# A change to a kernel

A Trainium2 kernel in raw Bass. Each change is traced through the code before it is run; then its result is given, and at the end why.

## The inputs

From the reference program:

~~~python
kernel_name = 'mk_vit_tower_d1_tok_img1024_r4_acc035'
~~~

The reference program's inputs, by name, type and shape:

~~~text
x: float32 [64, 3, 96, 96]
L0_tok_W1: float32 [768, 256]
L0_tok_b1: float32 [256]
L0_tok_W2: float32 [256, 256]
L0_tok_b2: float32 [256]
L0_attn_q_w: float32 [256, 256]
L0_attn_q_b: float32 [256]
L0_attn_k_w: float32 [256, 256]
L0_attn_k_b: float32 [256]
L0_attn_v_w: float32 [256, 256]
L0_attn_v_b: float32 [256]
L0_attn_o_w: float32 [256, 256]
L0_attn_o_b: float32 [256]
L0_ffn_task_ids: int32 [4]
L0_ffn_gw1: float32 [256, 512]
L0_ffn_gb1: float32 [512]
L0_ffn_gw2: float32 [512, 8]
L0_ffn_gb2: float32 [8]
L0_ffn_We1: float32 [8, 256, 512]
L0_ffn_be1: float32 [8, 512]
L0_ffn_We2: float32 [8, 512, 256]
L0_ffn_be2: float32 [8, 256]
L0_ffn_Ws1: float32 [256, 512]
L0_ffn_bs1: float32 [512]
L0_ffn_Ws2: float32 [512, 256]
L0_ffn_bs2: float32 [256]
~~~

## The kernel

This version passes the check below. Parts that the changes do not touch are left out, as marked.

~~~python
import concourse.bass as bass
from concourse import mybir
from contextlib import ExitStack
F32 = mybir.dt.float32
BF16 = mybir.dt.bfloat16
I32 = mybir.dt.int32
U32 = mybir.dt.uint32
ALU = mybir.AluOpType
ACT = mybir.ActivationFunctionType
AX = mybir.AxisListType
ds = bass.ds
P = 128
IMAGES, SEQ = 64, 36
D = 256
CD = D // P
KP = 768 // P
H, DH = 16, 16
HC = H // CD
HID = 512
CH = HID // P
E = 8
T = IMAGES * SEQ
NG = 3 * SEQ
GROUPS = -(-IMAGES // 3)
NL = T - (GROUPS - 1) * NG
ROW = D + 2
REGION = T + P
DUMMY = E * REGION
TILES = 2 * T // P + E - 1
EPS = 1e-5
QUART = 4
C_ID = 0
C_MASK = C_ID + P
C_HEAD = C_MASK + NG
C_TRI = C_HEAD + HC
C_IOTA = C_TRI + P
C_BASE = C_IOTA + E
C_LT = C_BASE + E
C_J = C_LT + E * E
C_TOK = C_J + TILES * E
C_PADT = C_TOK + GROUPS
C_VALID = C_PADT + 1
C_N = C_VALID + 1
CHOOSE = 4
ROUTE = 17
VGAP = P - DH
class Group:
    def __init__(self, turns, turn, r, count):
        self.turns, self.turn, self.r = turns, turn, r
        self.g = turn * turns + r
        self.par = r % 2
        known = isinstance(self.g, int)
        self.exists = not known or 0 <= self.g < count
        self.n = NL if known and self.g == GROUPS - 1 else NG
    def is_number(self, g):
        return isinstance(self.g, int) and self.g == g
    def use(self, slots):
        return self.turn * (self.turns // slots) + self.r // slots + 1
def wait(engine, semaphore, value):
    if isinstance(value, int) and value <= 0:
        return
    engine.wait_ge(semaphore, value)
def wait_alone(engine, semaphore, value):
    if isinstance(value, int) and value <= 0:
        return
    engine.wait_ge(semaphore, value)
    if not isinstance(value, int):
        engine.nop(nofuse=True)
def pipeline(engine, step, depth, count=GROUPS, turns=2):
    start = -(-(depth + 2) // turns) * turns
    stop = (count - 1) // turns * turns
    def run(turn, u):
        step(lambda s: Group(turns, turn + (u - s) // turns, (u - s) % turns, count))
    for t in range(start):
        run(t // turns, t % turns)
    with engine.Fori(start // turns, stop // turns) as turn:
        for u in range(turns):
            run(turn, u)
    for t in range(stop, count + depth):
        run(t // turns, t % turns)
def spread(ap, shape):
    return ap.unsqueeze(1).broadcast_to(shape)
def spread_in(ap, shape):
    return ap.unsqueeze(2).broadcast_to(shape)
def vit_kernel(nc, a):
    ctx = ExitStack()
    with ctx:
        def sb(name, shape, dt=F32):
            return ctx.enter_context(nc.sbuf_tensor(name, shape, dt))
        def sem(name):
            return ctx.enter_context(nc.semaphore(name))
        const = sb("const", [P, C_N])
# ... lines 93 to 109 left out
        gb1c, bs1c = cols[:, 3 * CD:3 * CD + CH], cols[:, 3 * CD + CH:3 * CD + 2 * CH]
        gb2c = cols[0:E, 3 * CD + 2 * CH:]
        rows = sb("rows", [P, 4 * D])
        b2r, vbr, obr, bs2r = (rows[:, i * D:(i + 1) * D] for i in range(4))
        we1 = sb("we1", [P, E * CD * HID])
        resid = sb("resid", [P, GROUPS * D])
        routed = sb("routed", [P, GROUPS * D])
        xn2t_all = sb("xn2t_all", [P, CD, T])
        expo = sb("expo", [P, 1])
        warm = sb("warm", [P, 1])
        arena = sb("arena", [P, E * CH * D + E * HID + E * D])
        we2 = arena[:, 0:E * CH * D]
        be1r = arena[:, E * CH * D:E * CH * D + E * HID]
# ... lines 123 to 136 left out
        def pair(*shape):
            return [piece(*shape), piece(*shape)]
# ... lines 139 to 160 left out
        xn2 = sb("xn2", [P, D])
        gh = [wqk[:, i, 0:CH * NG].rearrange("p (c n) -> p c n", c=CH) for i in range(2)]
        logit_t = [sb(f"logit_t{i}", [E, NG]) for i in range(2)]
        at_ = [E * CH * D]
        def batch(*shape):
            n = GROUPS
            for d in shape:
                n *= d
            v = arena[:, at_[0]:at_[0] + n]
            at_[0] += n
            if len(shape) == 1:
                return v.rearrange("p (g e) -> p g e", g=GROUPS)
            return v.rearrange("p (g k e) -> p g k e", g=GROUPS, k=shape[0])
        logit, order = sb("logit", [P, E]), sb("order", [P, E])
        whose = sb("whose", [P, E], U32)
        top, chosen = batch(E), batch(E)
        before = [batch(E) for i in range(2)]
        place_of, num, den = batch(E), batch(E), batch(E)
        topf, hot, hot_place = batch(2), batch(2, E), batch(2, E)
        gsum = batch(1)
        assert at_[0] <= E * CH * D + E * HID
        slot_f = sb("slot_f", [P, GROUPS * 2])
        gates = sb("gates", [P, GROUPS, 2])
        count_all = sb("count_all", [P, E])
        slot_i = [sb(f"slot_i{i}", [P, 2], U32) for i in range(2)]
        sent = [[sb(f"sent{k}{i}", [P, ROW]) for i in range(2)] for k in range(2)]
        pad = sb("pad", [P, ROW])
        tf = tokw[0:1, 0:8 * E + 5 * TILES * E]
        counts, ntile, start_t, end_t = (tf[:, i * E:(i + 1) * E] for i in range(4))
        wt = tf[:, 4 * E:5 * E]
        tb = [tf[:, 8 * E + i * TILES * E:8 * E + (i + 1) * TILES * E].rearrange("p (j e) -> p j e", e=E)
              for i in range(5)]
# ... lines 193 to 195 left out
        lt_tmp = sb("lt_tmp", [1, E * E])
        left = [0]
        def late(*shape):
            n = shape[0] * (shape[1] if len(shape) > 1 else 1)
            v = routed[:, left[0]:left[0] + n]
            left[0] += n
            assert left[0] <= GROUPS * D
            return v if len(shape) == 1 else v.rearrange("p (c n) -> p c n", c=shape[0])
        xe = [late(ROW) for i in range(4)]
        xe_t = [late(CD, P) for i in range(2)]
        epre = late(HID)
        ehid = [late(HID) for i in range(2)]
        ehid_t = [late(CH, P) for i in range(2)]
        ey = late(D)
        eout = [late(D) for i in range(2)]
        etok = [sb(f"etok{i}", [P, 1], U32) for i in range(4)]
        egate = [sb(f"egate{i}", [P, 1]) for i in range(4)]
        bank = [ctx.enter_context(nc.psum_tensor(f"bank{i}", [P, 512], F32)) for i in range(8)]
        def view(b, c, n):
            return bank[b][:, 0:c * NG].rearrange("p (c n) -> p c n", n=NG)[:, :, 0:n]
        S = {name: sem(name) for name in """
            const_in w1_in w2_in wqk_in wv_in wo_in cols_in rows_in gw1_in gw2_in ws1_in ws2_in we1_in late_in
            patch0_in patch1_in prep_dve prep_steps v_zeroed pool_steps
            emb_done pre_done tanh_done silu_done tok_done ln1_stat ln1_rstd ln1_done base_done t1_done xnt_ready
            qk_done v_done q_ready k_ready km_ready v_ready score_done smax_done diff_done exp_done pt_done
            probt_ready pv_done rsum_done rt_done rt_ready attt_ready o_done x1_done ln2_stat ln2_rstd ln2_done
            t3_done xn2t_ready routed_ready
            gh_done gelu_done logit_done logit_out logitt_done choose route htanh_done rank_done
            scatter0 scatter1 sent_steps sent_ready totals_done table_steps tabled pad_set pads_in padacc_in
            sh_done shgelu_done so_done acc_ready acc_in
            xe0_in xe1_in xe2_in xe3_in xet_done xet_ready meta_done eh_done epre_done egelu_done eht_done eht_ready
            ey_done eyb_done eout_ready ey_steps added out_done
        """.split()}
        block = ctx.enter_context(nc.Block())
        @block.sync
        def _(sp):
            def load(dst, src, s, n=16):
                sp.dma_start(dst, src).then_inc(S[s], 16)
            load(w1, a["w1"], "w1_in")
            def load_patch(G):
                if not G.exists:
                    return
                wait(sp, S["emb_done"], G.g - 1)
                if G.n == NG:
                    src = a["patch"][ds(G.g * P, P), :]
                else:
                    src = a["patch_last"]
                dst = patch[G.par][:, :, 0:G.n]
                sp.dma_start(dst, src.rearrange("p (k n) -> p k n", k=KP)).then_inc(S[f"patch{G.par}_in"], 16)
            load_patch(Group(2, 0, 0, GROUPS))
            load(cols[:], a["cols"], "cols_in")
# ... lines 247 to 253 left out
            def step(at):
                G = at(0)
                if isinstance(G.g, int) and G.g < 2:
                    return
                load_patch(G)
# ... lines 259 to 263 left out
            load(we1[:], a["we1"], "we1_in")
            sp.wait_ge(S["pv_done"], GROUPS)
            sp.wait_ge(S["rt_done"], GROUPS)
            load(we2, a["we2"], "late_in")
            sp.wait_ge(S["pad_set"], 1)
            sp.dma_start(a["slots"][DUMMY:DUMMY + P, :], pad[:]).then_inc(S["pads_in"], 16)
            sp.dma_start(a["acc"][T:T + P, :], pad[:, 0:D]).then_inc(S["acc_in"], 16)
            sp.wait_ge(S["tabled"], 1)
            for e in range(E):
                c = sp.value_load(count_i[0:1, e:e + 1], min_val=0, max_val=T)
                sp.dma_start(a["slots"][ds(c + e * REGION, P), :], pad[:]).then_inc(S["pads_in"], 16)
            sp.wait_ge(S["tabled"], 1)
            sp.wait_ge(S["sent_ready"], 1)
            load(be1r, a["be1"].broadcast_to([P, E * HID]), "late_in")
            load(be2r, a["be2"].broadcast_to([P, E * D]), "late_in")
            sp.wait_ge(S["pads_in"], 16 * (E + 1))
            sp.wait_ge(S["scatter0"], 16 * 2 * (GROUPS // 2))
            sp.wait_ge(S["scatter1"], 16 * 2 * (GROUPS // 2))
            def tile_load(j, u):
                r = sp.value_load(table[0:1, ds(j, 1)], min_val=0, max_val=DUMMY)
                wait(sp, S["xet_done"], j - 3)
                wait(sp, S["meta_done"], j - 3)
                sp.dma_start(xe[u], a["slots"][ds(r, P), :]).then_inc(S[f"xe{u}_in"], 16)
            for j in range(4):
                tile_load(j, j)
# ... lines 289 to 291 left out
            for j in range(TILES // 4 * 4, TILES):
                tile_load(j, j % 4)
            sp.wait_ge(S["added"], 16 * TILES)
        @block.tensor
        def _(pe):
            mm = nc.tensor.matmul
            def embed(G):
                n = G.n
                if G.is_number(0):
                    pe.wait_ge(S["w1_in"], 16)
                pe.wait_ge(S[f"patch{G.par}_in"], 16 * G.use(2))
                wait(pe, S["rt_ready"], G.g - 1)
                for m in range(CD):
# ... lines 305 to 318 left out
            def norm1_t(G):
                n = G.n
                if G.is_number(0):
                    pe.wait_ge(S["const_in"], 16)
                pe.wait_ge(S["ln1_done"], G.g + 1)
                for c in range(CD):
                    last = nc.tensor.transpose(bank[4][:, c * NG:c * NG + n], xn[0:n, c * P:(c + 1) * P],
                                               ident[0:n, 0:n])
                last.then_inc(S["t1_done"], 1)
            def project_qk(b, first, n):
                for c in range(CD):
                    m = first + c
                    for k in range(CD):
                        last = mm(bank[b][:, c * NG:c * NG + n], wqk[:, k, m * P:(m + 1) * P], xn_t[:, k, 0:n],
                                  start=k == 0, stop=k == CD - 1)
                last.then_inc(S["qk_done"], 1)
            def qkv(new, mid):
                G = new
                n = G.n
                if G.is_number(0):
                    for s in "wqk_in wv_in".split():
                        pe.wait_ge(S[s], 16)
                pe.wait_ge(S["xnt_ready"], G.g + 1)
                wait(pe, S["k_ready"], G.g)
                wait(pe, S["xn2t_ready"], G.g - 1)
                project_qk(6, CD, n)
                if mid.exists:
                    sums_t(mid)
                for k in range(CD):
                    last = mm(bank[5][0:n, 0:D], xn_t[:, k, 0:n], wv[:, k, :], start=k == 0, stop=k == CD - 1)
                last.then_inc(S["v_done"], 1)
                wait(pe, S["probt_ready"], G.g * 4)
                project_qk(0, 0, n)
# ... lines 352 to 362 left out
            def probs_t(G, j):
                n = G.n
                pe.wait_ge(S["exp_done"], G.g * 4 + j + 1)
                for i in range(QUART):
                    last = nc.tensor.transpose(bank[j][0:n, i * NG:i * NG + n], prob[0:n, j * QUART + i, 0:n],
                                               ident[0:n, 0:n])
                last.then_inc(S["pt_done"], 1)
            def values(G, j):
                n = G.n
                pe.wait_ge(S["v_ready"], G.g + 1)
                wait(pe, S["attt_ready"], G.g)
                c = j * QUART // HC
                pe.wait_ge(S["probt_ready"], G.g * 4 + j + 1)
                for h in range(j * QUART, (j + 1) * QUART):
                    at = VGAP + h * P - DH * (h % HC)
                    last = mm(bank[7][:, c * NG:c * NG + n], v_wide[G.par][0:n, at:at + P], prob_t[0:n, h, 0:n],
                              start=h % HC == 0, stop=h % HC == HC - 1)
                if h == H - 1:
                    last.then_inc(S["pv_done"], 1)
# ... lines 382 to 402 left out
            def norm2_t(G):
                n = G.n
                pe.wait_ge(S["ln2_done"], G.g + 1)
                for c in range(CD):
                    last = nc.tensor.transpose(bank[6][:, c * NG:c * NG + n], xn2[0:n, c * P:(c + 1) * P],
                                               ident[0:n, 0:n])
                last.then_inc(S["t3_done"], 1)
            def step_a(at):
# ... lines 411 to 419 left out
                if mid.exists:
                    probs_t(mid, 0)
                    probs_t(mid, 1)
                    probs_t(mid, 2)
                    values(mid, 0)
                    probs_t(mid, 3)
                    values(mid, 1)
                if new.exists:
                    norm1_t(new)
                if old.exists:
                    norm2_t(old)
                if mid.exists:
                    values(mid, 2)
                    values(mid, 3)
                if new.exists:
                    qkv(new, mid)
                elif mid.exists:
                    sums_t(mid)
            pipeline(pe, step_a, 2)
            def route_hidden(G):
                n = G.n
                wait(pe, S["gelu_done"], G.g - 1)
                for m in range(CH):
                    for k in range(CD):
                        last = mm(bank[G.par][:, m * NG:m * NG + n], gw1[:, k, m * P:(m + 1) * P],
                                  xn2t_all[:, k, ds(G.g * NG, n)], start=k == 0, stop=k == CD - 1)
                last.then_inc(S["gh_done"], 1)
            def route_logits(G):
                n = G.n
                pe.wait_ge(S["gelu_done"], G.g + 1)
                wait(pe, S["logit_out"], G.g - 1)
                for c in range(CH):
                    last = mm(bank[2 + G.par][0:E, 0:n], gw2[:, c, :], gh[G.par][:, c, 0:n], start=c == 0,
                              stop=c == CH - 1)
                last.then_inc(S["logit_done"], 1)
            def logits_t(G):
                n = G.n
                wait(pe, S["choose"], (G.g - 2) * CHOOSE + 1)
                wait_alone(pe, S["logit_out"], G.g + 1)
                nc.tensor.transpose(bank[4 + G.par][0:n, 0:E], logit_t[G.par][:, 0:n], ident[0:E, 0:E]).then_inc(
                    S["logitt_done"], 1)
            def step_b(at):
                new, mid, old = at(0), at(1), at(2)
                if new.exists:
                    route_hidden(new)
                if mid.exists:
                    route_logits(mid)
                if old.exists:
                    logits_t(old)
            pe.wait_ge(S["gw1_in"], 16)
            pe.wait_ge(S["gw2_in"], 16)
            pe.wait_ge(S["xn2t_ready"], GROUPS)
            pe.wait_ge(S["probt_ready"], 4 * GROUPS)
            pipeline(pe, step_b, 2)
            def rank():
                pe.wait_ge(S["route"], 11)
                ranks = bank[6][0:NG, 0:GROUPS * E]
                mm(ranks, tri[0:NG, 0:NG], chosen[0:NG].rearrange("p g e -> p (g e)"), start=True, stop=False)
                mm(ranks, ones[0:NG, 0:NG], before[1][0:NG].rearrange("p g e -> p (g e)"), start=False,
                   stop=True).then_inc(S["rank_done"], 1)
                mm(bank[7][0:1, 0:E], ones[0:NG, 0:1], count_all[0:NG, :], start=True, stop=True).then_inc(
                    S["totals_done"], 1)
            def shared_hidden(G):
                n = G.n
                wait(pe, S["shgelu_done"], G.g - 1)
                for m in range(CH):
                    for k in range(CD):
                        last = mm(bank[G.par][:, m * NG:m * NG + n], ws1[:, k, m * P:(m + 1) * P],
                                  xn2t_all[:, k, ds(G.g * NG, n)], start=k == 0, stop=k == CD - 1)
                last.then_inc(S["sh_done"], 1)
            def shared_out(G):
                n = G.n
                if G.is_number(0):
                    pe.wait_ge(S["choose"], CHOOSE * GROUPS)
                pe.wait_ge(S["shgelu_done"], G.g + 1)
                wait(pe, S["acc_ready"], G.g - 1)
# ... lines 496 to 498 left out
                last.then_inc(S["so_done"], 1)
            def step_c(at):
                if at(0).exists:
                    shared_hidden(at(0))
                if at(1).exists:
                    shared_out(at(1))
                if at(0).is_number(2):
                    rank()
# ... lines 507 to 509 left out
            pipeline(pe, step_c, 1)
            pe.wait_ge(S["tabled"], 1)
            pe.wait_ge(S["we1_in"], 16)
            pe.wait_ge(S["late_in"], 48)
            pe.wait_ge(S["shgelu_done"], GROUPS)
            pe.wait_ge(S["acc_ready"], GROUPS)
            def expert_of(G):
                return pe.value_load(table[0:1, ds(G.g + TILES, 1)], min_val=0, max_val=E - 1)
            def rows_t(G):
                u4 = G.r
                wait(pe, S["xet_ready"], G.g - 1)
                pe.wait_ge(S[f"xe{u4}_in"], 16 * G.use(4))
                for c in range(CD):
                    last = nc.tensor.transpose(bank[G.par][:, c * P:(c + 1) * P], xe[u4][:, c * P:(c + 1) * P],
                                               ident[:, :])
                last.then_inc(S["xet_done"], 1)
# ... lines 526 to 533 left out
            def hidden_t(G):
                pe.wait_ge(S["egelu_done"], G.g + 1)
                wait(pe, S["eht_ready"], G.g - 1)
                for c in range(CH):
                    last = nc.tensor.transpose(bank[4 + G.par][:, c * P:(c + 1) * P], ehid[G.par][:, c * P:(c + 1) * P],
                                               ident[:, :])
                last.then_inc(S["eht_done"], 1)
# ... lines 541 to 559 left out
        def _(act):
            def act_tanh(G):
                wait(act, S["silu_done"], G.g)
                act.wait_ge(S["pre_done"], G.g + 1)
                nc.scalar.activation(tanh_h[:, :, 0:G.n], pre[:, :, 0:G.n], ACT.Tanh, scale=0.5).then_inc(
                    S["tanh_done"], 1)
            def act_rt(G):
                act.wait_ge(S["rt_done"], G.g + 1)
                nc.scalar.copy(rsum_t[:, :, 0:G.n], view(4, 2 * CD, G.n)[:, CD:, :]).then_inc(S["rt_ready"], 1)
            def act_exp(G, j):
                n = G.n
                act.wait_ge(S["diff_done"], G.g * 4 + j + 1)
                wait(act, S["pt_done"], (G.g - 1) * 4 + j + 1)
                wait(act, S["rsum_done"], (G.g - 1) * 3 + 1)
                nc.scalar.activation(prob[0:n, j * QUART:(j + 1) * QUART, 0:n], diff[j % 2][0:n, :, 0:n], ACT.Exp,
                                     scale=DH ** -0.5).then_inc(S["exp_done"], 1)
            def act_probt(G, j):
                n = G.n
                act.wait_ge(S["pt_done"], G.g * 4 + j + 1)
                wait(act, S["pv_done"], G.g)
                nc.scalar.copy(prob_t[0:n, j * QUART:(j + 1) * QUART, 0:n], view(j, QUART, n)[0:n]).then_inc(
                    S["probt_ready"], 1)
            def act_xnt(G):
                act.wait_ge(S["t1_done"], G.g + 1)
                nc.scalar.copy(xn_t[:, :, 0:G.n], view(4, CD, G.n)).then_inc(S["xnt_ready"], 1)
            def act_xn2t(G):
                act.wait_ge(S["t3_done"], G.g + 1)
                nc.scalar.copy(xn2t_all[:, :, ds(G.g * NG, G.n)], view(6, CD, G.n)).then_inc(S["xn2t_ready"], 1)
            def act_qk(G, i, dst, b):
                n = G.n
                act.wait_ge(S["qk_done"], G.g * 2 + i + 1)
                for c in range(CD):
                    m = (1 - i) * CD + c
# ... lines 593 to 595 left out
            def step_a(at):
# ... lines 597 to 612 left out
                if new.exists:
                    wait(act, S["km_ready"], new.g * CD)
                    act_qk(new, 0, k_t, 6)
                if mid.exists:
                    act_rt(mid)
                if new.exists:
                    act_qk(new, 1, q_t[new.par], 0)
            act.wait_ge(S["cols_in"], 16)
            nc.scalar.activation(warm[:], cols[:, 0:1], ACT.Tanh)
            pipeline(act, step_a, 2)
            def act_gelu(G):
                n = G.n
                act.wait_ge(S["gh_done"], G.g + 1)
                wait(act, S["logit_done"], G.g - 1)
                for m in range(CH):
                    last = nc.scalar.activation(gh[G.par][:, m, 0:n], bank[G.par][:, m * NG:m * NG + n], ACT.Gelu,
                                                bias=gb1c[:, m:m + 1])
                last.then_inc(S["gelu_done"], 1)
            def step_b(at):
                if at(0).exists:
                    act_gelu(at(0))
            pipeline(act, step_b, 2)
            act.wait_ge(S["route"], 10)
            nc.scalar.activation(num[0:NG], num[0:NG], ACT.Tanh, scale=0.5).then_inc(S["htanh_done"], 1)
            def act_shared(G):
                n = G.n
                act.wait_ge(S["sh_done"], G.g + 1)
                act.wait_ge(S["logit_done"], GROUPS)
                wait(act, S["so_done"], G.g - 1)
                for m in range(CH):
                    last = nc.scalar.activation(gh[G.par][:, m, 0:n], bank[G.par][:, m * NG:m * NG + n],
                                                ACT.Gelu_apprx_tanh, bias=bs1c[:, m:m + 1])
                last.then_inc(S["shgelu_done"], 1)
            def acc_store(G):
                act.wait_ge(S["acc_ready"], G.g + 1)
                act.dma_start(a["acc"][ds(G.g * NG, G.n), :], resid[0:G.n, ds(G.g * D, D)]).then_inc(S["acc_in"], 16)
            def step_c(at):
                if at(0).exists:
                    act_shared(at(0))
                if at(2).exists:
                    acc_store(at(2))
            pipeline(act, step_c, 2)
            def act_rows(G):
                act.wait_ge(S["xet_done"], G.g + 1)
                nc.scalar.copy(xe_t[G.par][:, :, :], bank[G.par][:, 0:D].rearrange("p (c n) -> p c n", c=CD)).then_inc(
                    S["xet_ready"], 1)
            def act_egelu(G):
                act.wait_ge(S["epre_done"], G.g + 1)
                wait(act, S["eht_done"], G.g - 1)
                nc.scalar.activation(ehid[G.par][:, :], epre[:, :], ACT.Gelu_apprx_tanh).then_inc(S["egelu_done"], 1)
            def step_d(at):
                if at(0).exists:
                    act_rows(at(0))
                if at(1).exists:
                    act_egelu(at(1))
            pipeline(act, step_d, 3, TILES, 4)
        @block.vector
        def _(dve):
            V = nc.vector
# ... lines 672 to 685 left out
            def dve_silu(G):
                n = G.n
                dve.wait_ge(S["tanh_done"], G.g + 1)
                wait(dve, S["tok_done"], G.g)
                V.scalar_tensor_tensor(out=silu[:, :, 0:n], in0=tanh_h[:, :, 0:n], scalar=1.0, in1=pre[:, :, 0:n],
                                       op0=ALU.add, op1=ALU.mult).then_inc(S["silu_done"], 1)
            def largest(G, j):
                n = G.n
                dve.wait_ge(S["score_done"], G.g * 4 + j + 1)
                wait(dve, S["diff_done"], (G.g - 1) * 4 + j + 1)
                V.reduce_max(smax[0:n, j * QUART:(j + 1) * QUART], view(j, QUART, n)[0:n], AX.X).then_inc(
                    S["smax_done"], 1)
            def below(G, j):
                n = G.n
                dve.wait_ge(S["smax_done"], G.g * 4 + j + 1)
                wait(dve, S["exp_done"], G.g * 4 + j - 1)
                V.tensor_tensor(diff[j % 2][0:n, :, 0:n], view(j, QUART, n)[0:n],
                                spread_in(smax[0:n, j * QUART:(j + 1) * QUART], [n, QUART, n]),
                                ALU.subtract).then_inc(S["diff_done"], 1)
            def dve_token(G):
                n = G.n
# ... lines 707 to 713 left out
            def dve_norm1(G):
                n = G.n
                dve.wait_ge(S["ln1_rstd"], G.g * 2 + 2)
                wait(dve, S["t1_done"], G.g)
                V.tensor_scalar(xn[0:n, :], tok[0:n, :], mv[0:n, 0, 0:1], rstd[0:n, 0, :], ALU.subtract,
                                ALU.mult).then_inc(S["ln1_done"], 1)
            def dve_residual(G):
                n = G.n
# ... lines 722 to 729 left out
            def dve_norm2(G):
                n = G.n
                dve.wait_ge(S["ln2_rstd"], G.g * 2 + 2)
                wait(dve, S["t3_done"], G.g)
                wait(dve, S["routed_ready"], G.g)
                V.tensor_scalar(xn2[0:n, :], resid[0:n, ds(G.g * D, D)], mv[0:n, 1, 0:1], rstd[0:n, 1, :],
                                ALU.subtract, ALU.mult).then_inc(S["ln2_done"], 1)
            def dve_sums(G):
                n = G.n
# ... lines 739 to 746 left out
            def dve_attention(G):
                n = G.n
                dve.wait_ge(S["pv_done"], G.g + 1)
                dve.wait_ge(S["rt_ready"], G.g + 1)
                wait(dve, S["o_done"], G.g)
                V.tensor_tensor(att_t[:, :, 0:n], view(7, CD, n), rsum_t[:, :, 0:n], ALU.mult).then_inc(
                    S["attt_ready"], 1)
            def dve_values(G):
                n = G.n
                dve.wait_ge(S["v_done"], G.g + 1)
                dst = v_wide[G.par][0:n, VGAP:].rearrange("p (h d) -> p h d", d=P)[:, :, 0:DH]
                V.tensor_tensor(dst, bank[5][0:n, 0:D].rearrange("p (h d) -> p h d", d=DH),
                                vbr[0:n, :].rearrange("p (h d) -> p h d", d=DH), ALU.add).then_inc(S["v_ready"], 1)
# ... lines 760 to 793 left out
            def dve_logits(G):
                wait(dve, S["logitt_done"], G.g - 1)
                dve.wait_ge(S["logit_done"], G.g + 1)
                V.tensor_scalar(logit_t[G.par][:, 0:G.n], bank[2 + G.par][0:E, 0:G.n], gb2c, None, ALU.add).then_inc(
                    S["logit_out"], 1)
            def choose(G):
                n = G.n
                r = S["choose"]
                dve.wait_ge(S["logitt_done"], G.g + 1)
                V.tensor_copy(logit[0:n, :], bank[4 + G.par][0:n, 0:E]).then_inc(r, 1)
                wait_alone(dve, r, G.g * CHOOSE + 1)
                V.max(order[0:n, :], logit[0:n, :]).then_inc(r, 1)
                wait_alone(dve, r, G.g * CHOOSE + 2)
                V.max_index(whose[0:n, :], order[0:n, :], logit[0:n, :]).then_inc(r, 1)
                V.tensor_copy(of_group(top, E, G), order[0:n, :])
                dve.wait_ge(r, G.g * CHOOSE + 3)
                V.tensor_copy(of_group(topf, 2, G), whose[0:n, 0:2]).then_inc(r, 1)
            def of_group(x, width, G):
                return x[0:G.n].rearrange("p g e -> p (g e)")[:, ds(G.g * width, width)]
            def step_b(at):
                if at(1).exists:
                    dve_logits(at(1))
                if at(2).exists:
                    choose(at(2))
            dve.wait_ge(S["pv_done"], GROUPS)
            V.memset(top[:, GROUPS - 1, :], 0.0)
            V.memset(topf[:, GROUPS - 1, :], 0.0).then_inc(S["prep_dve"], 1)
            dve.wait_ge(S["prep_dve"], 2)
            pipeline(dve, step_b, 2)
            def dve_shared(G):
                n = G.n
                r = resid[0:n, ds(G.g * D, D)]
                dve.wait_ge(S["so_done"], G.g + 1)
                V.tensor_tensor(r, bank[4 + G.par][0:n, 0:D], r, ALU.add).then_inc(S["acc_ready"], 1)
            rt = S["route"]
            nth = [0]
            def after(instruction):
                nth[0] += 1
                instruction.then_inc(rt, 1)
                dve.wait_ge(rt, nth[0])
            dve.wait_ge(S["choose"], CHOOSE * GROUPS)
            a2 = lambda x: x[0:NG]
            four = [NG, GROUPS, 2, E]
# ... lines 837 to 841 left out
            V.memset(before[0][:, 0:1, :], 0.0)
            after(V.tensor_copy(a2(before[0])[:, 1:, :], a2(chosen)[:, 0:GROUPS - 1, :]))
            for i in range(5):
                old, new, by = a2(before[i % 2]), a2(before[(i + 1) % 2]), 1 << i
                V.tensor_copy(new[:, 0:by, :], old[:, 0:by, :])
                after(V.tensor_tensor(new[:, by:, :], old[:, by:, :], old[:, 0:GROUPS - by, :], ALU.add))
            after(V.tensor_tensor(a2(num), a2(top), a2(top)[:, :, 0:1].broadcast_to([NG, GROUPS, E]), ALU.subtract))
            after(V.tensor_tensor(count_all[0:NG, :], a2(before[1])[:, GROUPS - 1, :], a2(chosen)[:, GROUPS - 1, :],
                                  ALU.add))
            dve.wait_ge(S["htanh_done"], 1)
            after(V.tensor_scalar(a2(den), a2(num), -1.0, 1.0, ALU.mult, ALU.add))
            after(V.reciprocal(a2(den), a2(den)))
            after(V.scalar_tensor_tensor(out=a2(num).rearrange("p g e -> p (g e)"),
                                         in0=a2(num).rearrange("p g e -> p (g e)"), scalar=1.0,
                                         in1=a2(den).rearrange("p g e -> p (g e)"), op0=ALU.add, op1=ALU.mult))
            after(V.reduce_sum(a2(gsum).rearrange("p g e -> p (g e)"), a2(num), AX.X))
            after(V.reciprocal(a2(gsum), a2(gsum)))
            after(V.tensor_tensor(gates[0:NG], a2(num)[:, :, 0:2], a2(gsum).broadcast_to([NG, GROUPS, 2]), ALU.mult))
            assert nth[0] == ROUTE, nth[0]
            dve.wait_ge(S["routed_ready"], GROUPS)
            dve.wait_ge(S["pool_steps"], GROUPS)
            for g in range(2):
                dve_shared(Group(2, 0, g, GROUPS))
            dve.wait_ge(S["rank_done"], 1)
            after(V.tensor_tensor(a2(place_of), bank[6][0:NG, 0:GROUPS * E].rearrange("p (g e) -> p g e", e=E),
                                  spread(const[0:NG, C_BASE:C_BASE + E], [NG, GROUPS, E]), ALU.add))
            after(V.tensor_tensor(a2(hot_place), a2(hot), a2(place_of).unsqueeze(2).broadcast_to(four), ALU.mult))
            after(V.reduce_sum(slot_f[0:NG, :], a2(hot_place).rearrange("p g k e -> p (g k) e"), AX.X))
            st = S["table_steps"]
            done = [0]
            def then(instruction):
                done[0] += 1
                instruction.then_inc(st, 1)
                dve.wait_ge(st, done[0])
            def by_expert(x):
                return spread(x, [1, TILES, E])
            def table_first():
                dve.wait_ge(S["totals_done"], 1)
                then(V.tensor_copy(counts, bank[7][0:1, 0:E]))
                then(V.tensor_copy(count_i[:, 0:E], counts))
# ... lines 882 to 892 left out
            def table_rest():
                jv = const[0:1, C_J:C_J + TILES * E].rearrange("p (j e) -> p j e", e=E)
                then(V.tensor_tensor(tb[0], jv, by_expert(start_t), ALU.is_ge))
                then(V.tensor_tensor(tb[1], jv, by_expert(end_t), ALU.is_lt))
                then(V.tensor_tensor(tb[0], tb[0], tb[1], ALU.mult))
                then(V.scalar_tensor_tensor(out=tb[2], in0=jv, scalar=float(P), in1=by_expert(wt), op0=ALU.mult,
                                            op1=ALU.add))
            def table_sums():
                then(V.tensor_tensor(tb[3], tb[0], tb[2], ALU.mult))
                then(V.tensor_tensor(tb[4], tb[0], by_expert(const[0:1, C_IOTA:C_IOTA + E]), ALU.mult))
                then(V.reduce_sum(table_f[:, 0:TILES], tb[3], AX.X))
                then(V.reduce_sum(table_f[:, TILES:2 * TILES], tb[4], AX.X))
            def table_idle():
                then(V.reduce_sum(table_f[:, 2 * TILES:], tb[0], AX.X))
                then(V.tensor_scalar(table_f[:, 2 * TILES:], table_f[:, 2 * TILES:], -float(DUMMY), float(DUMMY),
                                     ALU.mult, ALU.add))
                then(V.tensor_tensor(table_f[:, 0:TILES], table_f[:, 0:TILES], table_f[:, 2 * TILES:], ALU.add))
                V.tensor_copy(table[:, :], table_f[:, 0:2 * TILES]).then_inc(S["tabled"], 1)
            def build(G):
                n = G.n
                st = S["sent_steps"]
                wait(dve, S[f"scatter{G.par}"], (G.use(2) - 1) * 32)
                for k in range(2):
                    out = sent[k][G.par]
                    V.tensor_copy(out[0:n, 0:D], routed[0:n, ds(G.g * D, D)])
                    V.tensor_copy(out[0:n, D:D + 1], const[0:n, ds(G.g + C_TOK, 1)])
                    V.tensor_copy(out[0:n, D + 1:D + 2],
                                  gates[0:n].rearrange("p g k -> p (g k)")[:, ds(G.g * 2 + k, 1)])
                V.tensor_copy(slot_i[G.par][0:n, :], slot_f[0:n, ds(G.g * 2, 2)]).then_inc(S["sent_ready"], 1)
            def step_c(at):
                if at(1).exists and not (at(1).is_number(0) or at(1).is_number(1)):
                    dve_shared(at(1))
                if at(0).exists:
                    build(at(0))
                for g, table_part in enumerate((table_first, table_rest, table_sums, table_idle)):
                    if at(0).is_number(g + 2):
                        table_part()
            pipeline(dve, step_c, 3)
            def expert_of(G):
                return dve.value_load(table[0:1, ds(G.g + TILES, 1)], min_val=0, max_val=E - 1)
            def dve_epre(G):
                e = expert_of(G)
                dve.wait_ge(S["eh_done"], G.g + 1)
                wait(dve, S["egelu_done"], G.g)
                V.tensor_tensor(epre[:, :], bank[2 + G.par][:, :], be1r[:, ds(e * HID, HID)], ALU.add).then_inc(
                    S["epre_done"], 1)
            def dve_eht(G):
                dve.wait_ge(S["eht_done"], G.g + 1)
                V.tensor_copy(ehid_t[G.par][:, :, :],
                              bank[4 + G.par][:, :].rearrange("p (c n) -> p c n", c=CH)).then_inc(S["eht_ready"], 1)
            def dve_meta(G):
                dve.wait_ge(S[f"xe{G.r}_in"], 16 * G.use(4))
                wait(dve, S["added"], (G.g - 3) * 16)
                V.tensor_copy(etok[G.r][:, :], xe[G.r][:, D:D + 1])
                V.tensor_copy(egate[G.r][:, :], xe[G.r][:, D + 1:D + 2]).then_inc(S["meta_done"], 1)
            def dve_ey(G):
                e = expert_of(G)
                dve.wait_ge(S["ey_done"], G.g + 1)
                dve.wait_ge(S["meta_done"], G.g + 1)
                V.tensor_tensor(ey[:, :], bank[6 + G.par][:, 0:D], be2r[:, ds(e * D, D)], ALU.add).then_inc(
                    S["ey_steps"], 1)
                wait(dve, S["added"], (G.g - 1) * 16)
                dve.wait_ge(S["ey_steps"], G.g * 2 + 1)
                V.tensor_scalar(eout[G.par][:, :], ey[:, :], egate[G.r][:, :], None, ALU.mult).then_inc(
                    S["ey_steps"], 1)
            def step_d(at):
                if at(3).exists:
                    dve_eht(at(3))
                if at(1).exists:
                    dve_epre(at(1))
                    dve_meta(at(1))
                if at(3).exists:
                    dve_ey(at(3))
            dve.wait_ge(S["late_in"], 48)
            pipeline(dve, step_d, 3, TILES, 4)
        @block.gpsimd
        def _(pool):
            G_ = nc.gpsimd
            G_.memset(expo[:], -0.5)
            G_.memset(v_wide[0], 0.0)
            G_.memset(v_wide[1], 0.0).then_inc(S["v_zeroed"], 1)
            G_.memset(pad[:], 0.0).then_inc(S["prep_steps"], 1)
            pool.wait_ge(S["const_in"], 16)
            pool.wait_ge(S["prep_steps"], 1)
            G_.tensor_copy(pad[:, D:D + 1], const[:, C_PADT:C_PADT + 1]).then_inc(S["pad_set"], 1)
            pool.wait_ge(S["rows_in"], 16)
            def pool_rstd(G, i, stat_sem, steps, rstd_sem):
                n = G.n
                wait_alone(pool, S[stat_sem], (G.g + 1) * steps)
                G_.tensor_scalar(rstd[0:n, i, :], mv[0:n, i, 1:2], EPS, None, ALU.add).then_inc(S[rstd_sem], 1)
                pool.wait_ge(S[rstd_sem], G.g * 2 + 1)
                G_.tensor_tensor(rstd[0:n, i, :], rstd[0:n, i, :], expo[0:n, :], ALU.pow).then_inc(S[rstd_sem], 1)
            def pool_base(G):
                n = G.n
                G_.tensor_tensor(resid[0:n, ds(G.g * D, D)], tok[0:n, :], obr[0:n, :], ALU.add).then_inc(
                    S["base_done"], 1)
            def pool_keep(G):
                n = G.n
                r = resid[0:n, ds(G.g * D, D)]
                wait_alone(pool, S["ln2_done"], G.g + 1)
                G_.tensor_copy(routed[0:n, ds(G.g * D, D)], xn2[0:n, :]).then_inc(S["routed_ready"], 1)
                G_.tensor_tensor(r, r, bs2r[0:n, :], ALU.add).then_inc(S["pool_steps"], 1)
            def pool_keys(G):
                n = G.n
                pool.wait_ge(S["k_ready"], G.g + 1)
                for c in range(CD):
                    last = G_.tensor_tensor(km[G.par][:, c * HC:(c + 1) * HC, 0:n],
                                            spread(k_t[:, c, 0:n], [P, HC, n]),
                                            spread_in(const[:, C_HEAD:C_HEAD + HC], [P, HC, n]), ALU.mult)
                    last.then_inc(S["km_ready"], 1)
            def step_a(at):
# ... lines 1004 to 1011 left out
                    pool_keep(old)
                if new.exists:
                    pool_keys(new)
            pipeline(pool, step_a, 2)
            def send(G):
                n = G.n
                wait_alone(pool, S["sent_ready"], G.g + 1)
                for k in range(2):
                    G_.indirect_dma_start(
                        out=a["slots"], out_offset=bass.IndirectOffsetOnAxis(ap=slot_i[G.par][0:n, k:k + 1], axis=0),
                        in_=sent[k][G.par][0:n, :], in_offset=None).then_inc(S[f"scatter{G.par}"], 16)
            def step_c(at):
                if at(0).exists:
                    send(at(0))
            pipeline(pool, step_c, 1)
            def add_rows(G):
                pool.wait_ge(S["ey_steps"], (G.g + 1) * 2)
                wait_alone(pool, S["added"], G.g * 16)
                G_.indirect_dma_start(
                    out=a["acc"], out_offset=bass.IndirectOffsetOnAxis(ap=etok[G.r][:, 0:1], axis=0),
                    in_=eout[G.par][:, :], in_offset=None, compute_op=ALU.add).then_inc(S["added"], 16)
            def step_d(at):
                if at(3).exists:
                    add_rows(at(3))
            pool.wait_ge(S["acc_in"], 16 * (GROUPS + 1))
            pipeline(pool, step_d, 3, TILES, 4)
            pool.wait_ge(S["added"], 16 * TILES)
def constants():
    import numpy as np
# ... lines 1041 to 1057 left out
def kernel(**inputs):
# ... lines 1059 to 1062 left out
    C, G, PS = 3, 6, 16
    def chunks(w):
        return np.ascontiguousarray(w.reshape(-1, P, w.shape[-1]).transpose(1, 0, 2))
# ... lines 1066 to 1092 left out
    a = {k[3:]: nc.dram_tensor(k, v.shape, F32, kind="ExternalInput").ap() for k, v in arrays.items()}
    a["slots"] = nc.dram_tensor("slots", [DUMMY + P, ROW], F32, kind="Internal").ap()
    a["acc"] = nc.dram_tensor("out_acc", [T + P, D], F32, kind="ExternalOutput").ap()
# ... lines 1096 to 1099 left out
~~~

## The check

Each version is built for the chip and then run in the instruction-level simulator with its race detector on. The run must end, and the outputs must be finite and agree with the reference within bounds. A version can fail by a data race, a semaphore race, a deadlock, NaN or inf, wrong values, a read of memory that it has not written, or a refusal by the build. The simulator fills memory that was never written with NaN and refuses most reads of bytes that still belong to an earlier tile.

## Change 1, to the kernel above

~~~diff
--- before.py
+++ after.py
@@ -23,7 +23,7 @@
 NG = 3 * SEQ
 GROUPS = -(-IMAGES // 3)
 NL = T - (GROUPS - 1) * NG
-ROW = D + 2
+ROW = D + 1 + E
 REGION = T + P
 DUMMY = E * REGION
 TILES = 2 * T // P + E - 1
@@ -41,8 +41,8 @@
 C_PADT = C_TOK + GROUPS
 C_VALID = C_PADT + 1
 C_N = C_VALID + 1
-CHOOSE = 4
-ROUTE = 17
+CHOOSE = 5
+ROUTE = 16
 VGAP = P - DH
 class Group:
     def __init__(self, turns, turn, r, count):
@@ -113,7 +113,7 @@
         b2r, vbr, obr, bs2r = (rows[:, i * D:(i + 1) * D] for i in range(4))
         we1 = sb("we1", [P, E * CD * HID])
         resid = sb("resid", [P, GROUPS * D])
-        routed = sb("routed", [P, GROUPS * D])
+        routed = sb("routed", [P, GROUPS * ROW])
         xn2t_all = sb("xn2t_all", [P, CD, T])
         expo = sb("expo", [P, 1])
         warm = sb("warm", [P, 1])
@@ -173,17 +173,16 @@
             return v.rearrange("p (g k e) -> p g k e", g=GROUPS, k=shape[0])
         logit, order = sb("logit", [P, E]), sb("order", [P, E])
         whose = sb("whose", [P, E], U32)
-        top, chosen = batch(E), batch(E)
+        chosen = batch(E)
         before = [batch(E) for i in range(2)]
         place_of, num, den = batch(E), batch(E), batch(E)
         topf, hot, hot_place = batch(2), batch(2, E), batch(2, E)
         gsum = batch(1)
         assert at_[0] <= E * CH * D + E * HID
         slot_f = sb("slot_f", [P, GROUPS * 2])
-        gates = sb("gates", [P, GROUPS, 2])
+        slot_i = sb("slot_i", [P, GROUPS * 2], U32)
+        slot_now = [sb(f"slot_now{i}", [P, 2], U32) for i in range(2)]
         count_all = sb("count_all", [P, E])
-        slot_i = [sb(f"slot_i{i}", [P, 2], U32) for i in range(2)]
-        sent = [[sb(f"sent{k}{i}", [P, ROW]) for i in range(2)] for k in range(2)]
         pad = sb("pad", [P, ROW])
         tf = tokw[0:1, 0:8 * E + 5 * TILES * E]
         counts, ntile, start_t, end_t = (tf[:, i * E:(i + 1) * E] for i in range(4))
@@ -199,7 +198,7 @@
             n = shape[0] * (shape[1] if len(shape) > 1 else 1)
             v = routed[:, left[0]:left[0] + n]
             left[0] += n
-            assert left[0] <= GROUPS * D
+            assert left[0] <= GROUPS * ROW
             return v if len(shape) == 1 else v.rearrange("p (c n) -> p c n", c=shape[0])
         xe = [late(ROW) for i in range(4)]
         xe_t = [late(CD, P) for i in range(2)]
@@ -221,7 +220,7 @@
             probt_ready pv_done rsum_done rt_done rt_ready attt_ready o_done x1_done ln2_stat ln2_rstd ln2_done
             t3_done xn2t_ready routed_ready
             gh_done gelu_done logit_done logit_out logitt_done choose route htanh_done rank_done
-            scatter0 scatter1 sent_steps sent_ready totals_done table_steps tabled pad_set pads_in padacc_in
+            scatter0 scatter1 sent_steps sent_ready slot_ready totals_done table_steps tabled pad_set pads_in padacc_in
             sh_done shgelu_done so_done acc_ready acc_in
             xe0_in xe1_in xe2_in xe3_in xet_done xet_ready meta_done eh_done epre_done egelu_done eht_done eht_ready
             ey_done eyb_done eout_ready ey_steps added out_done
@@ -424,12 +423,12 @@
                     values(mid, 0)
                     probs_t(mid, 3)
                     values(mid, 1)
+                    values(mid, 2)
                 if new.exists:
                     norm1_t(new)
                 if old.exists:
                     norm2_t(old)
                 if mid.exists:
-                    values(mid, 2)
                     values(mid, 3)
                 if new.exists:
                     qkv(new, mid)
@@ -472,7 +471,7 @@
             pe.wait_ge(S["probt_ready"], 4 * GROUPS)
             pipeline(pe, step_b, 2)
             def rank():
-                pe.wait_ge(S["route"], 11)
+                pe.wait_ge(S["route"], 10)
                 ranks = bank[6][0:NG, 0:GROUPS * E]
                 mm(ranks, tri[0:NG, 0:NG], chosen[0:NG].rearrange("p g e -> p (g e)"), start=True, stop=False)
                 mm(ranks, ones[0:NG, 0:NG], before[1][0:NG].rearrange("p g e -> p (g e)"), start=False,
@@ -632,7 +631,7 @@
                 if at(0).exists:
                     act_gelu(at(0))
             pipeline(act, step_b, 2)
-            act.wait_ge(S["route"], 10)
+            act.wait_ge(S["choose"], CHOOSE * GROUPS)
             nc.scalar.activation(num[0:NG], num[0:NG], ACT.Tanh, scale=0.5).then_inc(S["htanh_done"], 1)
             def act_shared(G):
                 n = G.n
@@ -805,7 +804,7 @@
                 V.max(order[0:n, :], logit[0:n, :]).then_inc(r, 1)
                 wait_alone(dve, r, G.g * CHOOSE + 2)
                 V.max_index(whose[0:n, :], order[0:n, :], logit[0:n, :]).then_inc(r, 1)
-                V.tensor_copy(of_group(top, E, G), order[0:n, :])
+                V.tensor_scalar(of_group(num, E, G), logit[0:n, :], order[0:n, 0:1], None, ALU.subtract).then_inc(r, 1)
                 dve.wait_ge(r, G.g * CHOOSE + 3)
                 V.tensor_copy(of_group(topf, 2, G), whose[0:n, 0:2]).then_inc(r, 1)
             def of_group(x, width, G):
@@ -816,7 +815,7 @@
                 if at(2).exists:
                     choose(at(2))
             dve.wait_ge(S["pv_done"], GROUPS)
-            V.memset(top[:, GROUPS - 1, :], 0.0)
+            V.memset(num[:, GROUPS - 1, :], 0.0)
             V.memset(topf[:, GROUPS - 1, :], 0.0).then_inc(S["prep_dve"], 1)
             dve.wait_ge(S["prep_dve"], 2)
             pipeline(dve, step_b, 2)
@@ -845,7 +844,6 @@
                 old, new, by = a2(before[i % 2]), a2(before[(i + 1) % 2]), 1 << i
                 V.tensor_copy(new[:, 0:by, :], old[:, 0:by, :])
                 after(V.tensor_tensor(new[:, by:, :], old[:, by:, :], old[:, 0:GROUPS - by, :], ALU.add))
-            after(V.tensor_tensor(a2(num), a2(top), a2(top)[:, :, 0:1].broadcast_to([NG, GROUPS, E]), ALU.subtract))
             after(V.tensor_tensor(count_all[0:NG, :], a2(before[1])[:, GROUPS - 1, :], a2(chosen)[:, GROUPS - 1, :],
                                   ALU.add))
             dve.wait_ge(S["htanh_done"], 1)
@@ -856,7 +854,9 @@
                                          in1=a2(den).rearrange("p g e -> p (g e)"), op0=ALU.add, op1=ALU.mult))
             after(V.reduce_sum(a2(gsum).rearrange("p g e -> p (g e)"), a2(num), AX.X))
             after(V.reciprocal(a2(gsum), a2(gsum)))
-            after(V.tensor_tensor(gates[0:NG], a2(num)[:, :, 0:2], a2(gsum).broadcast_to([NG, GROUPS, 2]), ALU.mult))
+            rows_out = routed[0:NG, :].rearrange("p (g r) -> p g r", g=GROUPS)
+            V.tensor_copy(rows_out[:, :, D:D + 1], const[0:NG, C_TOK:C_TOK + GROUPS].unsqueeze(2))
+            after(V.tensor_tensor(rows_out[:, :, D + 1:], a2(num), a2(gsum).broadcast_to([NG, GROUPS, E]), ALU.mult))
             assert nth[0] == ROUTE, nth[0]
             dve.wait_ge(S["routed_ready"], GROUPS)
             dve.wait_ge(S["pool_steps"], GROUPS)
@@ -867,6 +867,7 @@
                                   spread(const[0:NG, C_BASE:C_BASE + E], [NG, GROUPS, E]), ALU.add))
             after(V.tensor_tensor(a2(hot_place), a2(hot), a2(place_of).unsqueeze(2).broadcast_to(four), ALU.mult))
             after(V.reduce_sum(slot_f[0:NG, :], a2(hot_place).rearrange("p g k e -> p (g k) e"), AX.X))
+            V.tensor_copy(slot_i[0:NG, :], slot_f[0:NG, :]).then_inc(S["sent_ready"], 1)
             st = S["table_steps"]
             done = [0]
             def then(instruction):
@@ -908,22 +909,9 @@
                                      ALU.mult, ALU.add))
                 then(V.tensor_tensor(table_f[:, 0:TILES], table_f[:, 0:TILES], table_f[:, 2 * TILES:], ALU.add))
                 V.tensor_copy(table[:, :], table_f[:, 0:2 * TILES]).then_inc(S["tabled"], 1)
-            def build(G):
-                n = G.n
-                st = S["sent_steps"]
-                wait(dve, S[f"scatter{G.par}"], (G.use(2) - 1) * 32)
-                for k in range(2):
-                    out = sent[k][G.par]
-                    V.tensor_copy(out[0:n, 0:D], routed[0:n, ds(G.g * D, D)])
-                    V.tensor_copy(out[0:n, D:D + 1], const[0:n, ds(G.g + C_TOK, 1)])
-                    V.tensor_copy(out[0:n, D + 1:D + 2],
-                                  gates[0:n].rearrange("p g k -> p (g k)")[:, ds(G.g * 2 + k, 1)])
-                V.tensor_copy(slot_i[G.par][0:n, :], slot_f[0:n, ds(G.g * 2, 2)]).then_inc(S["sent_ready"], 1)
             def step_c(at):
                 if at(1).exists and not (at(1).is_number(0) or at(1).is_number(1)):
                     dve_shared(at(1))
-                if at(0).exists:
-                    build(at(0))
                 for g, table_part in enumerate((table_first, table_rest, table_sums, table_idle)):
                     if at(0).is_number(g + 2):
                         table_part()
@@ -936,15 +924,14 @@
                 wait(dve, S["egelu_done"], G.g)
                 V.tensor_tensor(epre[:, :], bank[2 + G.par][:, :], be1r[:, ds(e * HID, HID)], ALU.add).then_inc(
                     S["epre_done"], 1)
+                dve.wait_ge(S[f"xe{G.r}_in"], 16 * G.use(4))
+                wait(dve, S["added"], (G.g - 3) * 16)
+                V.tensor_copy(etok[G.r][:, :], xe[G.r][:, D:D + 1])
+                V.tensor_copy(egate[G.r][:, :], xe[G.r][:, ds(e + (D + 1), 1)]).then_inc(S["meta_done"], 1)
             def dve_eht(G):
                 dve.wait_ge(S["eht_done"], G.g + 1)
                 V.tensor_copy(ehid_t[G.par][:, :, :],
                               bank[4 + G.par][:, :].rearrange("p (c n) -> p c n", c=CH)).then_inc(S["eht_ready"], 1)
-            def dve_meta(G):
-                dve.wait_ge(S[f"xe{G.r}_in"], 16 * G.use(4))
-                wait(dve, S["added"], (G.g - 3) * 16)
-                V.tensor_copy(etok[G.r][:, :], xe[G.r][:, D:D + 1])
-                V.tensor_copy(egate[G.r][:, :], xe[G.r][:, D + 1:D + 2]).then_inc(S["meta_done"], 1)
             def dve_ey(G):
                 e = expert_of(G)
                 dve.wait_ge(S["ey_done"], G.g + 1)
@@ -960,7 +947,6 @@
                     dve_eht(at(3))
                 if at(1).exists:
                     dve_epre(at(1))
-                    dve_meta(at(1))
                 if at(3).exists:
                     dve_ey(at(3))
             dve.wait_ge(S["late_in"], 48)
@@ -990,7 +976,7 @@
                 n = G.n
                 r = resid[0:n, ds(G.g * D, D)]
                 wait_alone(pool, S["ln2_done"], G.g + 1)
-                G_.tensor_copy(routed[0:n, ds(G.g * D, D)], xn2[0:n, :]).then_inc(S["routed_ready"], 1)
+                G_.tensor_copy(routed[0:n, ds(G.g * ROW, D)], xn2[0:n, :]).then_inc(S["routed_ready"], 1)
                 G_.tensor_tensor(r, r, bs2r[0:n, :], ALU.add).then_inc(S["pool_steps"], 1)
             def pool_keys(G):
                 n = G.n
@@ -1015,14 +1001,18 @@
             pipeline(pool, step_a, 2)
             def send(G):
                 n = G.n
-                wait_alone(pool, S["sent_ready"], G.g + 1)
+                wait_alone(pool, S[f"scatter{G.par}"], (G.use(2) - 1) * 32)
+                G_.tensor_copy(slot_now[G.par][0:n, :], slot_i[0:n, ds(G.g * 2, 2)]).then_inc(S["slot_ready"], 1)
+                wait_alone(pool, S["slot_ready"], G.g + 1)
                 for k in range(2):
                     G_.indirect_dma_start(
-                        out=a["slots"], out_offset=bass.IndirectOffsetOnAxis(ap=slot_i[G.par][0:n, k:k + 1], axis=0),
-                        in_=sent[k][G.par][0:n, :], in_offset=None).then_inc(S[f"scatter{G.par}"], 16)
+                        out=a["slots"],
+                        out_offset=bass.IndirectOffsetOnAxis(ap=slot_now[G.par][0:n, k:k + 1], axis=0),
+                        in_=routed[0:n, ds(G.g * ROW, ROW)], in_offset=None).then_inc(S[f"scatter{G.par}"], 16)
             def step_c(at):
                 if at(0).exists:
                     send(at(0))
+            pool.wait_ge(S["sent_ready"], 1)
             pipeline(pool, step_c, 1)
             def add_rows(G):
                 pool.wait_ge(S["ey_steps"], (G.g + 1) * 2)
~~~

### Trace

1. The hunks, in order.
   - `ROW` goes from 258 to 256+1+8 = 265. `CHOOSE` becomes 5 and `ROUTE` 16.
   - `routed` becomes `GROUPS * ROW` wide, and the `late` bound follows.
   - `top`, `gates` and `sent` go. `slot_i` becomes one [P,44] tensor, and `slot_now` and `slot_ready` are new.
   - PE: `values(mid, 2)` moves ahead of `norm1_t`/`norm2_t` (bank 7). `rank` waits `route` 10.
   - ACT: the tanh on `num` waits `choose`.
   - DVE: `choose` writes `num`, the memset is of `num`, the `num` subtract leaves the route chain, and tokens and eight gates go into `routed`. `slot_i` is converted once; `build` goes; `dve_meta` merges into `dve_epre`.
   - Pool: `pool_keep` uses stride `ROW`; `send` copies `slot_now` and scatters from `routed`.

2. Space. `routed` grows by 22*9*4 = 792 bytes per partition, `slot_i` and `slot_now` together grow from 16 to 192 bytes, and `pad` by 28. Removed are `sent` (4*258*4 = 4128) and `gates` (176). The net is a reduction. `late` uses 4*265 + 512 + 512 + 1024 + 1024 + 256 + 512 = 4900 of 5830 columns, so its assert holds.

3. Does the route count agree? The old total of 17 and rank's 11 imply three `after` calls in the omitted lines 837 to 841, then one copy, five loop adds, `num` and `count_all`: 3+1+5+1+1 = 11. Six more give 17. Without `num`, `count_all` is the 10th and the gates product the 16th. `rank` at 10 still covers `chosen`, `before[1]` and `count_all`. Whether the omitted lines name `top` cannot be seen.

4. `choose`, group 0: copy gives 1, max 2, max_index 3, the new tensor_scalar 4, topf 5. The new instruction reads `logit` (covered by the wait for 1) and `order[0:n, 0:1]` (covered by the wait for 2). It is an fp32 [n,1] scalar in SBUF, legal on VectorE. The wait for 3 precedes the read of `whose`. Could increment 4 satisfy that wait early? Both come from one queue, which the Trainium skill's PSUM page calls strict FIFO for VectorE, with engine-attached updates firing on completion. The count cannot reach 3 through the tensor_scalar before max_index.
   - Next group: `tensor_copy(logit...)` overwrites what the tensor_scalar read. This is a write after a read on one engine, with the topf copy between. The VectorE page holds the next op until the pipe empties, and warns only of reads after writes. No fault here.
   - The last group, 21, has n = 36. `num[:, 21, :]` was memset, so rows 36 to 107 hold 0. Its counts are 106 to 110.
   - PE's `(G.g - 2) * CHOOSE + 1` is still the copy of group g-2.

5. Is `num` safe in place? ACT waits `CHOOSE * GROUPS` = 110, which is the final topf copy, behind every write of `num`. DVE next touches `num` after `htanh_done`. The memset of `num` sits at arena offset 8192+704, where phase-A pieces may have lived; their layout is omitted. Its printed guards are `pv_done` 22 and DVE's own program position after `dve_norm2(21)`, whose `ln2_rstd` wait stands behind the statistics of that group. The old batch region started at 8192 in the same place. No printed line shows a live reader there.

6. Gate values. `num` is now logit minus maximum in expert order. (1+t)/(1-t) with t = tanh(x/2) gives exp(x), and `gsum` sums eight, as before. Each row carries all eight probabilities, and a tile of expert e picks column `e + 257`, at most 264 < 265. This equals the old top-two entry for that expert. Pad rows are memset over all 265 columns, so gate 0 with token `C_PADT`; idle tiles use e = 0 and those same pads.

7. `routed` writes. Pool fills columns g*265..g*265+255; DVE fills g*265+256..g*265+264 before waiting `routed_ready`. Do they collide? For g = 21, Pool ends at 5820 and DVE writes 5821 to 5829; bytes are disjoint in every group. The shapes are [108,22,1] from `const` and [108,22,8] with `gsum` broadcast from [108,22,1]. Every byte in rows 0:n is written before the scatter.

8. `sent_ready`. DVE waits `routed_ready` 22, later writes `slot_f` through `after`, converts all 44 columns into `slot_i` and increments once. Pool waits 1 before the scatter loop, so Pool's own writes of `routed`, DVE's columns and `slot_i` are all covered. SP also waits 1 before loading `be1r` over the batch region; by then `num`, `gsum`, `hot_place` and `place_of` have been consumed, and PE's reads of `chosen` and `before[1]` ended with `rank_done`.

9. `send`. Group 0: no scatter wait, copy, `slot_ready` 1, two DMAs. Group 2: turn 1, `use(2)` = 2, waits `scatter0` 32, so both earlier DMAs have finished with `slot_now[0]`. Group 12 waits 192, group 21 waits `scatter1` 320. Totals reach 352, what SP awaits. The waits are at full multiples with nothing later in flight on that semaphore, which meets the DMA page's warning about intermediate counts. The copy is followed by a wait on its own semaphore before the descriptors read it. The source now has a register offset; whether the builder takes that beside an indirect output is not stated by the Trainium skill.

10. Reuse of `routed` by `xe` and the other late tiles: could a tile load overwrite rows still being scattered? SP waits 352 on both scatter semaphores before `tile_load(0, 0)`, and every other late tile is written downstream of `xe*_in`. This is closed by those two waits.

11. Removed `build`: the waits it held on scatter now live in `send`. Table parts still run at groups 2 to 5, inside the unrolled first six trips. The merged meta code keeps its order, `xe*_in` and `added` waits; `tile_load` still waits `meta_done`.

12. `values(mid, 2)` moved. It needs `probt_ready` 4g+3, fed by `probs_t(mid, 2)` issued earlier. Heads 8 to 11 open c = 1 after c = 0 closed in `values(mid, 1)`, so bank 7's groups do not interleave. Would ACT sit in `act_xnt(new)` or `act_xn2t(old)`, which need the later transposes, before `act_probt(mid, 2)`? That order is in omitted lines 597 to 612; printed lines show no cycle.

13. No fault is established. The riskiest new access is the scatter reading `routed` directly; it closes through `pool.wait_ge(S["sent_ready"], 1)` in front and SP's scatter waits behind. The remaining doubts are a deadlock over ACT's unseen order and the register-offset source. The forecast is a pass.

Verdict before the run: it passes the check (chance of passing: 77 in 100).

### Result

The version failed with a data race.

~~~text
RaceCondition: Single-core race (core 0)
WRITE(logit) without proper synchronization with prior op READ(logit) which is DVE instruction #540, but this WRITE is only synchronized with DVE instructions through #539.
Prior Instruction I-4363 : DVE TensorScalarPtr out=[dt.float32@arena_set+8896:[[14336, 108], [1, 8]]] in=[dt.float32@logit_set:[[8, 108], [1, 8]], dt.float32@order_set:[[8, 108], [1, 1]]] op0=AluOpType.subtract reverse0=False op1=AluOpType.bypass reverse1=False apply_transpose=False is_tensor_scalar_addr=False is_scalar_tensor_tensor=False is_tensor_tensor_scan=False negate_second_output=False  update:S[choose]++1
Current Instruction I-4370 : DVE TensorCopy wait:S[logitt_done]>=2 out=[dt.float32@logit_set:[[8, 108], [1, 8]]] in=[dt.float32@bank5_set:[[512, 108], [1, 8]]]  update:S[choose]++1
~~~

## Trying a fix

The write is `V.tensor_copy(logit[0:n, :], ...)` of group 1: it reads bank5 and waits `logitt_done` 2. The prior read, I-4363, DVE instruction #540, is the added `V.tensor_scalar` of group 0, whose output at arena+8896 is `num`. In `choose` that subtract makes count 4, but the last wait on `choose` before the next group is still `G.g * CHOOSE + 3`. It covers `V.max_index`, evidently #539, and stops there. The old copy to `top` read only `order`, so 3 covered every reader of `logit`. Step 4 excused this as a write after a read on one engine. A repair must wait for the subtract before `logit` is overwritten. Raising the existing wait to 4 does so, covers `whose` too, and adds no instruction. No other printed line has the same slip.

~~~diff
--- before.py
+++ after.py
@@ -806,5 +806,5 @@
                 V.max_index(whose[0:n, :], order[0:n, :], logit[0:n, :]).then_inc(r, 1)
                 V.tensor_scalar(of_group(num, E, G), logit[0:n, :], order[0:n, 0:1], None, ALU.subtract).then_inc(r, 1)
-                dve.wait_ge(r, G.g * CHOOSE + 3)
+                dve.wait_ge(r, G.g * CHOOSE + 4)
                 V.tensor_copy(of_group(topf, 2, G), whose[0:n, 0:2]).then_inc(r, 1)
             def of_group(x, width, G):
~~~

Counts 1 to 4 all precede this wait in program order, so it cannot deadlock; the total stays 110. The next `logit` write then follows the subtract. The next `order` and `whose` writes wait for later counts, which include the subtract and the `topf` copy. Phase A evidently ran without deadlock. Later phases remain untested: the strided DVE writes beside Pool's columns of `routed`, and the scatters reading `routed`. A hidden second fault there is the main risk. Chance of passing: 81 in 100.

The patched version stopped with an error in the simulator.

~~~text
ValueError: Unsupported input/output APs
~~~

### A second try, on top of the first

The race is no longer reported, so the first cause stands, and a second fault it had hidden shows. The new message names neither instruction nor line. The likely source is `send`: `in_=routed[0:n, ds(G.g * ROW, ROW)]` stands beside an indirect output. `pipeline` unrolls only the first and last groups; inside `Fori`, `G.g` is an expression, so the source starts at a register-held offset. Before the change every indirect DMA had a static source, `sent[k][G.par]` or `eout[G.par]`. Width or row pitch is an unlikely cause, since `eout` is itself a slice of `routed`. Step 9 raised this doubt. A repair must give each scatter a static source. Running the 22 sends from a Python loop does so and keeps the direct scatter; restoring staging tiles would undo part of the change.

~~~diff
--- before.py
+++ after.py
@@ -1010,9 +1010,7 @@
                         out_offset=bass.IndirectOffsetOnAxis(ap=slot_now[G.par][0:n, k:k + 1], axis=0),
                         in_=routed[0:n, ds(G.g * ROW, ROW)], in_offset=None).then_inc(S[f"scatter{G.par}"], 16)
-            def step_c(at):
-                if at(0).exists:
-                    send(at(0))
             pool.wait_ge(S["sent_ready"], 1)
-            pipeline(pool, step_c, 1)
+            for g in range(GROUPS):
+                send(Group(2, g // 2, g % 2, GROUPS))
             def add_rows(G):
                 pool.wait_ge(S["ey_steps"], (G.g + 1) * 2)
~~~

`Group(2, g // 2, g % 2, GROUPS)` gives integers, so sources, index slices and waits become constants. The counts do not move: `slot_ready` reaches 22, each scatter semaphore 352, and group 21 keeps 36 rows. No space is added. The main risk is the attribution, since the message names no line: the strided token copy into `rows_out`, with its last dimension of one, is another candidate. A fault in the expert phase may also still be hidden. Chance of passing: 69 in 100.

The patched version passed the check.

The run confirms both patches together; it was not run on a chip. The wait for 4 cures the race, at the cost of holding the topf copy behind the subtract; a wait for 4 placed before the next `logit` copy would also serve. Unrolling fixes the source offset, but also the `slot_i` offset and the waits, so the source alone is not proven the culprit. The token copy into `rows_out`, the other candidate named above, is cleared: the patch left it as it was, and the run passed. It gives up Pool's `Fori` around `send`.

## Why change 1 failed

The deciding rule comes from the first message: issue order does not order a write after a read between two VectorE compute instructions; a wait or an explicit drain must cover the reader. In the passing kernel max_index was the last reader of `logit`, and the wait for 3 covered it.

The second rule is inferred, and the last run fits it without isolating it: the simulator appears to refuse an indirect DMA whose source starts at a register-held offset. The old `sent[k][G.par]` was static even inside `Fori`, since `G.par` is a Python integer.

Whether the race harms a chip was not run. The VectorE page measures stale reads after writes and removes those with one intervening op; topf stands between here. It also says that an op that is not held starts earlier, so whether harm is possible is not settled.

The trace in hindsight. Step 4 found the exact pair, "`tensor_copy(logit...)` overwrites what the tensor_scalar read", and dismissed it: "No fault here." It assumed that queue order satisfies the race detector and rested on the page's stale-read warning naming only reads after writes. It cited the pipe drain without the same page's remark that an op not held starts earlier. Strict FIFO did answer the other question, whether 3 could be met early.

Step 5 places the memset at 8192+704; that is the start of `num`, and group 21 lies 168 columns further.

Step 9 raised the doubt that probably mattered second, the register offset of the source, but put it to the builder. The first run got past the build, and the next stopped in the simulator. The patched version, in which `send` has constant offsets, passed. Step 13 kept this among its remaining doubts, yet left step 4's pair out.

Step 12's doubt is answered: PE raises `logitt_done` only after all of its `step_a`, so the first run had already passed the moved `values(mid, 2)` without a deadlock.

To carry over. When a compute instruction that reads a reused buffer is added, check that a wait before the buffer's next write covers it, by its own increment or by a later compute instruction's increment on the same engine (or, on one engine, an explicit drain), even on the same VectorE queue. This detector does not accept issue order for a write after a read between two VectorE compute instructions.
